# A change to a kernel

A Trainium2 kernel in raw Bass for eight cores. Each change is traced through the code before it is run; then its result is given, and at the end why.

## The inputs

From the reference program:

~~~python
kernel_name = 'mk_flamingo_gated_d4_seqx_r8_6dfb48'
~~~

The reference program's inputs, by name, type and shape, before any split over the cores:

~~~text
x: float32 [4, 512, 128]
ctx_1024: float32 [4, 77, 128]
mask_Bx1xSxS2_if1: int32 [4, 1, 512, 77]
mask_BxS2_bk0: bool [4, 77]
g_xattn: float32 [4]
g_ffn: float32 [4]
L0_xattn_qkv_w: float32 [384, 128]
L0_xattn_qkv_b: float32 [384]
L0_xattn_sa_out_w: float32 [128, 128]
L0_xattn_sa_out_b: float32 [128]
L0_xattn_in_proj_w: float32 [384, 128]
L0_xattn_in_proj_b: float32 [384]
L0_xattn_mha_out_w: float32 [128, 128]
L0_xattn_mha_out_b: float32 [128]
L0_xattn_lin1_w: float32 [512, 128]
L0_xattn_lin1_b: float32 [512]
L0_xattn_lin2_w: float32 [128, 512]
L0_xattn_lin2_b: float32 [128]
L0_xattn_ln1_g: float32 [128]
L0_xattn_ln1_b: float32 [128]
L0_xattn_ln2_g: float32 [128]
L0_xattn_ln2_b: float32 [128]
L0_xattn_ln3_g: float32 [128]
L0_xattn_ln3_b: float32 [128]
L0_ffn_gate_w: float32 [16, 128]
L0_ffn_gate_b: float32 [16]
L0_ffn_We1: float32 [16, 128, 64]
L0_ffn_be1: float32 [16, 64]
L0_ffn_We2: float32 [16, 64, 128]
L0_ffn_be2: float32 [16, 128]
L0_ffn_We3: float32 [16, 128, 64]
L0_ffn_be3: float32 [16, 64]
L0_ffn_ws1: float32 [128, 128]
L0_ffn_bs1: float32 [128]
L0_ffn_ws2: float32 [128, 128]
L0_ffn_bs2: float32 [128]
L0_ffn_ws3: float32 [128, 128]
L0_ffn_bs3: float32 [128]
L1_xattn_Wv: float32 [8, 8]
L1_xattn_Wk: float32 [8, 8]
L1_xattn_Wq: float32 [8, 8]
L1_xattn_Wo: float32 [128, 128]
L1_xattn_bo: float32 [128]
L1_ffn_gate_w: float32 [8, 128]
L1_ffn_gate_b: float32 [8]
L1_ffn_W1: float32 [8, 128, 512]
L1_ffn_b1: float32 [8, 512]
L1_ffn_W2: float32 [8, 512, 128]
L1_ffn_b2: float32 [8, 128]
L2_xattn_ln_x_w: float32 [128]
L2_xattn_ln_x_b: float32 [128]
L2_xattn_ln_l_w: float32 [128]
L2_xattn_ln_l_b: float32 [128]
L2_xattn_Wq: float32 [128, 512]
L2_xattn_Wkv: float32 [128, 1024]
L2_xattn_q_scale: float32 [64]
L2_xattn_k_scale: float32 [64]
L2_xattn_Wo: float32 [512, 128]
L2_xattn_ln_o_w: float32 [128]
L2_xattn_ln_o_b: float32 [128]
L2_ffn_gate_w: float32 [8, 128]
L2_ffn_expert_bias: float32 [8]
L2_ffn_w1: float32 [8, 128, 352]
L2_ffn_w2: float32 [8, 352, 128]
L2_ffn_w3: float32 [8, 128, 352]
L3_xattn_Wq1: float32 [128, 128]
L3_xattn_Wk1: float32 [128, 128]
L3_xattn_Wv1: float32 [128, 128]
L3_xattn_Wq2: float32 [128, 128]
L3_xattn_Wk2: float32 [128, 128]
L3_xattn_Wv2: float32 [128, 128]
L3_xattn_fc1_w: float32 [128, 128]
L3_xattn_fc1_b: float32 [128]
L3_xattn_fc2_w: float32 [128, 128]
L3_xattn_fc2_b: float32 [128]
L3_xattn_ln1_g: float32 [128]
L3_xattn_ln1_b: float32 [128]
L3_xattn_ln2_g: float32 [128]
L3_xattn_ln2_b: float32 [128]
L3_xattn_ln3_g: float32 [128]
L3_xattn_ln3_b: float32 [128]
L3_ffn_W_fc: float32 [512, 128]
L3_ffn_b_fc: float32 [512]
L3_ffn_A_fc: float32 [16, 128]
L3_ffn_B_fc: float32 [512, 16]
L3_ffn_W_proj: float32 [128, 512]
L3_ffn_b_proj: float32 [128]
L3_ffn_A_proj: float32 [16, 512]
L3_ffn_B_proj: float32 [128, 16]
~~~

## The kernel

This version passes the check below. Parts that the changes do not touch are left out, as marked.

~~~python
from contextlib import ExitStack
import concourse.bass as bass
from concourse import mybir
F32 = mybir.dt.float32
I32 = mybir.dt.int32
U8 = mybir.dt.uint8
U16 = mybir.dt.uint16
BF16 = mybir.dt.bfloat16
ALU = mybir.AluOpType
ACT = mybir.ActivationFunctionType
AX = mybir.AxisListType
P = 128
B, T, S2 = 4, 512, 77
NT = T // P
HALF = T // 2
CORES = 8
J = 2
OWN, OTHER = 0, 1
# ... lines 19 to 39 left out
PAIR_NORMS = ["l0_in", "l0_1", "l0_2", "l0_3", "l0_moe", "l1_in", "l1_moe"]
OWN_NORMS = ["l2_lat", "l2_out", "l2_moe", "l3_in", "l3_1"]
HALF_NORMS = ["l3_2", "l3_3", "l3_ffn"]
def starts(widths):
    out, at = {}, 0
# ... lines 45 to 49 left out
class Order:
    def __init__(self, *pair, own=()):
        self.pair, self.own = list(pair), list(own)
    def __call__(self, name, j=J - 1):
        if name in self.pair:
            return self.pair.index(name) * J + j + 1
        return len(self.pair) * J + self.own.index(name) + 1
# ... lines 57 to 59 left out
    def tag(self, ins):
        ins.then_inc(self.s, 1)
        self.n += 1
# ... lines 63 to 65 left out
    def link(self, ins):
        self.tag(ins)
        self.settle()
def flamingo_kernel(nc, x, ctx_t, ctx_k, attn_mask, key_mask, earlier, half, gates, blocks, cols, rows, consts, picks, own_values,
                    gate16, be2, l1_gate, l2_gate, We1, We2, We3, W1, W2, w1, w2, w3, A_fc, B_fc, A_proj, B_proj, out):
    with ExitStack() as ctx:
# ... lines 72 to 80 left out
        psum = ctx.enter_context(nc.psum_tensor("psum", [P, 8, 512], F32))
        def bank(j, k):
            return psum[:, 4 * j + k, :]
# ... lines 84 to 87 left out
        picks_sb = sb("picks_sb", [P, P + 8 + 8 * P], U16)
# ... lines 89 to 103 left out
        own_values_sb = sb("own_values_sb", [P, 2, 5 * P], U16)
# ... lines 105 to 108 left out
        def blk(name):
            return blocks_sb[:, BLOCKS.index(name), :]
        def col(name):
            i = COLS.index(name)
            return cols_sb[:, i:i + 1]
# ... lines 114 to 124 left out
        FA = [sb(f"FA{j}", [P, T]) for j in range(J)]
        FB = [sb(f"FB{j}", [P, T]) for j in range(J)]
        FC = [sb(f"FC{j}", [P, T]) for j in range(J)]
# ... lines 128 to 136 left out
        def take(n, rows_=P):
            a = arena[0:rows_, used[0]:used[0] + n]
            used[0] += n
            assert used[0] <= 15104, used[0]
            return a
# ... lines 142 to 149 left out
        loaded_l0 = sem("loaded_l0")
# ... lines 151 to 159 left out
        ROUNDS = [(0, 1), (B - 1, B - 2)]
# ... lines 161 to 164 left out
        def setup_pe(pe):
# ... lines 166 to 168 left out
            nc.tensor.matmul(psum[:, 1, 0:P], blk("l1_k"), blk("l1_q"), start=True, stop=True).then_inc(fold_prod, 1)
# ... lines 170 to 175 left out
        def setup_dve(dve):
            dve.wait_ge(loaded, 16 * len(FIRST_LOADS))
            nc.vector.tensor_tensor(qk_scale[:, :], col("l2_qs"), col("l2_ks"), ALU.mult).then_inc(setup_most, 1)
# ... lines 179 to 181 left out
            nc.vector.tensor_copy(blk("l1_q"), psum[:, 1, 0:P]).then_inc(folded, 1)
# ... lines 183 to 185 left out
            nc.vector.tensor_tensor(gated_bias[:, 1:2], col("l1_bo"), tg_sb[:, 1:2], ALU.mult).then_inc(folded, 1)
# ... lines 187 to 195 left out
        def stages_of(r):
            LAST = r == len(ROUNDS) - 1
            def rsem(name):
                return sem(f"{name}_{r}")
            norm_in = rsem("norm_in")
            norm_var = rsem("norm_var")
            norm_rstd = rsem("norm_rstd")
            norm_xn = rsem("norm_xn")
            norm_out = rsem("norm_out")
            norm_T = rsem("norm_T")
# ... lines 206 to 246 left out
            def dve_norm_stats(dve, ch, name, j):
                n = norm_tiles(name)
                dve.wait_ge(norm_in, norm(name, j))
                for t in range(n):
                    ch.tag(nc.vector.bn_stats(stats[j][:, t, :], norm_bank(name, j, 3)[:, t * P:(t + 1) * P]))
                ch.settle()
                for t in range(n):
                    ch.tag(nc.vector.bn_aggr(mv[j][:, t, :], stats[j][:, t, :]))
                ch.settle()
                if name == "l2_lat":
                    ins = nc.vector.tensor_scalar(var[j][:, 0:n], mv[j][:, 0:n, 1], 1.0 + EPS, EPS * EPS,
                                                  ALU.mult, ALU.add)
                else:
                    ins = nc.vector.tensor_scalar(var[j][:, 0:n], mv[j][:, 0:n, 1], EPS, None, ALU.add)
                ins.then_inc(norm_var, 1)
            def dve_norm_scale(dve, name, j):
                dve.wait_ge(norm_rstd, norm(name, j))
                for t in range(norm_tiles(name)):
                    nc.vector.tensor_scalar(XN[j][:, t, :], norm_bank(name, j, 3)[:, t * P:(t + 1) * P],
                                            mv[j][:, t, 0:1], rstd[j][:, t:t + 1],
                                            ALU.subtract, ALU.mult).then_inc(norm_xn, 1)
# ... lines 268 to 272 left out
            def pool_norm(pool, name, lanes=None):
                n = norm_tiles(name)
                for j in lanes or lanes_of(name):
                    pool.wait_ge(norm_var, norm(name, j))
                    nc.gpsimd.tensor_tensor(rstd[j][:, 0:n], var[j][:, 0:n], minus_half[:, 0:n], ALU.pow)\
                        .then_inc(norm_rstd, 1)
            def act_norm(act, name, buf, g=None, b=None, lanes=None):
                for j in lanes or lanes_of(name):
                    act.wait_ge(norm_out, norm(name, j))
                    dst = buf[j][:, :] if name in PAIR_NORMS else buf[OWN][:, tokens(j)]
                    src = norm_bank(name, j, 2)
                    if g is None:
                        ins = nc.scalar.activation(dst, src, ACT.Identity)
                    else:
                        ins = nc.scalar.activation(dst, src, ACT.Identity, bias=col(b), scale=col(g))
                    ins.then_inc(norm_T, 1)
            def first_max(ch, src, oh, mx, first, n, t):
                wide = [P, t, n]
                ch.link(nc.vector.tensor_reduce(mx, src, AX.X, ALU.max))
                ch.link(nc.vector.tensor_tensor(oh, src, mx.unsqueeze(2).to_broadcast(wide), ALU.is_equal))
                ch.link(nc.vector.tensor_tensor(oh, oh, first.unsqueeze(1).to_broadcast(wide), ALU.mult))
                ch.link(nc.vector.tensor_reduce(mx, oh, AX.X, ALU.max))
                ch.link(nc.vector.tensor_tensor(oh, oh, mx.unsqueeze(2).to_broadcast(wide), ALU.is_equal))
# ... lines 296 to 303 stand in the diff
            ctx_flat_made = rsem("ctx_flat_made")
            att_padded = rsem("att_padded")
            HU = 8
            FLAT = HU * S2
            CHUNKS = -(-FLAT // P)
            GROUP = 32
            UNITS_OF = {"l0": 2, "l1": 4}
            HEAD_DIM = {"l0": 16, "l1": 8}
            att_units = {"l0": [(j, t, 0) for j in range(J) for t in range(NT)],
                         "l1": [(j, 2 * tp + s, h) for j in range(J) for tp in range(NT // 2) for h in range(2)
                                for s in range(2)]}
# ... lines 315 to 326 stand in the diff
            k_heads = [take(2 * HU * S2) for _ in range(J)]
            ctx_flat = [take(CHUNKS * P) for _ in range(J)]
            v_flat = [take(CHUNKS * P).rearrange("p (c f) -> p c f", f=P) for _ in range(J)]
            mask_in = [FC[j][:, 0:NT * S2].bitcast(I32) for j in range(J)]
            blocked = [sb(f"blocked{j}", [P, NT * S2], BF16)[:, :] for j in range(J)]
            def flat_values(j):
                return psum[:, 4 * j:4 * j + 2, :].rearrange("p b n -> p (b n)")[:, 4 * P - P:4 * P + 4 * P]
            def pe_keys_values(j, keys, values):
                nc.tensor.matmul(bank(j, 0)[:, 0:S2], keys, ctxT[j][:, :], start=True, stop=True)
                for c in range(CHUNKS):
                    last = nc.tensor.matmul(flat_values(j)[:, c * P:(c + 1) * P], ctx_flat[j][:, c * P:(c + 1) * P],
                                            values, start=True, stop=True)
                return last
            def dve_own_values(j, layer):
                own = own_values_sb[:, ("l0", "l1").index(layer), :].bitcast(BF16)
                return nc.vector.tensor_tensor(v_flat[j].rearrange("p c f -> p (c f)"), flat_values(j), own, ALU.mult)
            def group_parts(layer, group):
# ... lines 344 to 351 stand in the diff
                return psum[:, 4:6, :].rearrange("p b n -> p (b n)")[:, 0:CHUNKS * P]
            def by_head(w):
# ... lines 354 to 379 stand in the diff
                        last = nc.tensor.transpose(turned_chunks()[:, c * P:(c + 1) * P],
                                                   weights[u % RING][:, c * P:(c + 1) * P], ident)
                    last.then_inc(att_turned, 1)
                def outputs_of(b):
                    j, t, _ = units[ub * b]
                    pe.wait_ge(att_moved, base + ub * (b + 1))
                    parts_of = [group_parts(layer, g) for g in range(P // GROUP)]
                    for i in range(max(len(chunks) for _, chunks in parts_of)):
                        for g, (half, chunks) in enumerate(parts_of):
                            if i < len(chunks):
                                rows_ = slice(g * GROUP, (g + 1) * GROUP)
                                w = weights_t[(b * ub // 2 + half) % 4]
                                last = nc.tensor.matmul(psum[rows_, 6 + j, t * P:(t + 2) * P],
                                                        v_flat[j][:, chunks[i], rows_], w[:, chunks[i], :],
# ... lines 394 to 416 stand in the diff
                if second_norm:
                    second_norm()
                for n in range(1, RING - 1):
                    exps(n)
                for n in range(len(units)):
                    u, g, s = base + n, n // 2, n % 2
                    if n + RING - 1 < len(units):
                        exps(n + RING - 1)
                    act.wait_ge(att_turned, u + 1)
                    if g >= 4:
                        act.wait_ge(att_pv, base + 2 * (g - 4) + 2)
                    nc.scalar.activation(weights_t[g % 4][:, :, s * P:(s + 1) * P],
                                         turned_chunks().rearrange("p (c q) -> p c q", q=P), ACT.Copy).then_inc(att_moved, 1)
                    if n in meanwhile:
# ... lines 431 to 482 stand in the diff
                for j in range(J):
                    pe_norm_in(pe, "l0_in", j, XT[j][:, :], 0 if r == 0 else None)
                if r == 0:
                    setup_pe(pe)
                    pe_keep_warm(bank(1, 2), 4)
                    setup_spread_pe(pe)
                    pe.wait_ge(setup_most, 3)
                for j in range(J):
                    pe_norm_out(pe, "l0_in", j)
                pe.wait_ge(folded, 1)
                for j in range(J):
                    pe.wait_ge(norm_T, norm("l0_in", j))
                    nc.tensor.matmul(bank(j, 3), blk("l0_v"), FA[j][:, :], start=True, stop=True).then_inc(l0_prod, 1)
                for j in range(J):
                    pe.wait_ge(l0_dve, l0_d("r1", j))
                    pe_norm_in(pe, "l0_1", j, FC[j][:, :], warm=2)
                pe.wait_ge(ctx_flat_made, J)
                pe.wait_ge(loaded_l0, 16 * len(L0_LOADS))
                for j in range(J):
                    pe_keys_values(j, blk("l0_k"), blk("l0_mv")).then_inc(l0_prod, 1)
                for j in range(J):
                    pe_norm_out(pe, "l0_1", j)
                for j in range(J):
                    pe.wait_ge(norm_T, norm("l0_1", j))
                    nc.tensor.matmul(bank(j, 3), blk("l0_q"), FA[j][:, :], start=True, stop=True).then_inc(l0_prod, 1)
                pe.wait_ge(l0_act, l0_a("q", 0))
# ... lines 509 to 515 stand in the diff
                    pe_norm_in(pe, "l0_2", j, FB[j][:, :])
                for j in range(J):
                    pe_norm_out(pe, "l0_2", j)
                for j in range(J):
                    pe.wait_ge(norm_T, norm("l0_2", j))
                    for c in range(4):
                        last = nc.tensor.matmul(bank(j, c), blk(f"l0_up{c}"), FA[j][:, :], start=True, stop=True)
                    last.then_inc(l0_prod, 1)
                for j in range(J):
                    pe.wait_ge(l0_act, l0_a("up", j))
# ... lines 526 to 529 left out
                for j in range(J):
                    pe.wait_ge(l0_dve, l0_d("r3", j))
                    pe_norm_in(pe, "l0_3", j, FB[j][:, :])
                for j in range(J):
                    pe_norm_out(pe, "l0_3", j)
            def l0_attn_act(act):
                act_norm(act, "l0_in", FA)
                for j in range(J):
                    act.wait_ge(l0_prod, l0_p("kv", j))
                    nc.scalar.activation(k_feat[j], bank(j, 0)[:, 0:S2], ACT.Identity, bias=col("l0_bk"))\
                        .then_inc(l0_act, 1)
                act_norm(act, "l0_1", FA, "ln1_g", "ln1_b")
                for j in range(J):
# ... lines 543 to 551 stand in the diff
                    for c in range(4):
                        last = nc.scalar.activation(hidden[j][:, c * T:(c + 1) * T], bank(j, c), ACT.Relu,
                                                    bias=col(f"l0_bup{c}"))
                    last.then_inc(l0_act, 1)
                act_norm(act, "l0_3", FA, "ln3_g", "ln3_b")
            def l0_attn_dve(dve, ch):
                for j in range(J):
                    dve_norm_stats(dve, ch, "l0_in", j)
                if r == 0:
# ... lines 561 to 569 left out
                for j in range(J):
                    dve.wait_ge(l0_prod, l0_p("sa", j))
                    nc.vector.scalar_tensor_tensor(FC[j][:, :], bank(j, 3), col("l0_bo"), FA[j][:, :],
                                                   ALU.add, ALU.add).then_inc(l0_dve, 1)
                dve_norm(dve, ch, "l0_1")
                def keys_values(j):
                    dve.wait_ge(l0_act, l0_a("k", j))
                    ch.tag(dve_own_values(j, "l0"))
                    nc.vector.tensor_tensor(k_heads[j][:, 0:HU * S2].rearrange("p (h s) -> p h s", s=S2),
                                            k_feat[j].unsqueeze(1).to_broadcast([P, HU, S2]),
# ... lines 580 to 588 stand in the diff
                for j in range(J):
                    dve.wait_ge(l0_prod, l0_p("down", j))
                    nc.vector.scalar_tensor_tensor(FB[j][:, :], bank(j, 0), col("l0_bdown"), FA[j][:, :],
                                                   ALU.add, ALU.add).then_inc(l0_dve, 1)
                dve_norm(dve, ch, "l0_3")
                for j in range(J):
                    dve.wait_ge(norm_T, norm("l0_3", j))
                    nc.vector.scalar_tensor_tensor(XT[j][:, :], FA[j][:, :], tg_sb[:, 0:1], XT[j][:, :],
                                                   ALU.mult, ALU.add).then_inc(x_new, 1)
            def l0_attn_pool(pool):
                pool_norm(pool, "l0_in")
                pool.wait_ge(ctx_in, 16 * 2 * J * (r + 1))
                for j in range(J):
                    nc.gpsimd.memset(ctx_flat[j][:, FLAT:], 0.0)
                    nc.gpsimd.tensor_copy(by_head(ctx_flat[j][:, 0:FLAT]),
                                          ctxT[j][:, :].unsqueeze(1).to_broadcast([P, HU, S2])).then_inc(ctx_flat_made, 1)
# ... lines 605 to 608 left out
            route_e = rsem("route_e")
            route_x = rsem("route_x")
# ... lines 611 to 630 left out
            def route_centre(ch, name, logits, n, js=PAIR):
# ... lines 632 to 636 left out
                for j, s in zip(js, src):
                    nc.vector.tensor_tensor(logit[j][:, :, 0:n], s, route_max[j].unsqueeze(2).to_broadcast(wide),
                                            ALU.subtract).then_inc(route_e, 1)
# ... lines 640 to 693 left out
            PAIRS = 8
            l0m_prod = rsem("l0m_prod")
            l0m_p = Order("gate", "turn", "y")
            l0m_route = rsem("l0m_route")
            l0m_ct = rsem("l0m_ct")
            l0m_early = rsem("l0m_early")
            l0m_pair = rsem("l0m_pair")
            l0m_mid = rsem("l0m_mid")
            l0m_front = rsem("l0m_front")
            l0m_silu = rsem("l0m_silu")
            l0m_hid = rsem("l0m_hid")
            l0m_back = rsem("l0m_back")
            l0m_units = [(p, j) for p in range(PAIRS) for j in range(J)]
            l0m_ahead = l0m_units[:L0_EARLY] + [(PAIRS, j) for j in range(J)]
            def l0_moe_pe(pe):
# ... lines 709 to 714 left out
                for j in range(J):
                    pe.wait_ge(norm_T, norm("l0_moe", j))
                    pe_logits(pe, bank(j, 2), FA[j], gate16_sb[:, :], 16).then_inc(l0m_prod, 1)
# ... lines 718 to 724 left out
                for v, (p, j) in enumerate(l0m_ahead):
                    if v == L0_EARLY:
                        for i in range(J):
                            pe.wait_ge(l0m_route, i + 1)
                            pe_turn_combine(pe, bank(i, 2), i, 16).then_inc(l0m_prod, 1)
# ... lines 730 to 732 left out
                for j in range(J):
                    pe.wait_ge(l0m_mid, len(l0m_ahead) - J + j + 1)
                    nc.tensor.matmul(bank(j, 3), blk("l0_s2"), m0_hid[j], start=True, stop=False).then_inc(l0m_back, 1)
# ... lines 736 to 756 left out
                pe_keys_values(0, blk("l1_q"), blk("l1_v")).then_inc(l1_prod, 1)
                back(len(l0m_units) - 1)
            def l0_moe_act(act):
                act_norm(act, "l0_moe", FA)
                route_exp(act, "l0", 16)
                for v, (p, j) in enumerate(l0m_ahead):
                    if v == L0_EARLY:
                        for i in range(J):
                            act.wait_ge(l0m_prod, l0m_p("turn", i))
                            nc.scalar.activation(combine_f[i], turned(bank(i, 2), 16), ACT.Copy)
                            nc.scalar.activation(combine_t[i], turned(bank(i, 2), 16), ACT.Copy).then_inc(l0m_ct, 1)
# ... lines 768 to 771 left out
                    nc.scalar.activation(m0_lin[j], bank(j, 1), ACT.Identity,
                                         bias=col(f"be3_{p}" if p < PAIRS else "bs3")).then_inc(l0m_pair, 1)
                for u, (p, j) in enumerate(l0m_units):
                    if u >= L0_EARLY:
                        act.wait_ge(l0m_front, u + 1)
                        act.wait_ge(l0m_hid, u - J + 1)
                        nc.scalar.activation(m0_gate[j], bank(j, 0), ACT.Silu, bias=col(f"be1_{p}")).then_inc(l0m_silu, 1)
            def l0_moe_dve(dve, ch):
# ... lines 780 to 802 left out
                for u, (p, j) in enumerate(l0m_units):
# ... lines 804 to 815 left out
                    nc.vector.tensor_tensor(m0_hid[j], bank(j, 2), mid, ALU.mult).then_inc(l0m_hid, 1)
                for j in range(J):
                    dve.wait_ge(l0m_back, len(l0m_units) + j + 1)
                    nc.vector.scalar_tensor_tensor(XT[j][:, :], bank(j, 3), tg_sb[:, 4:5], XT[j][:, :],
                                                   ALU.mult, ALU.add).then_inc(x_new, 1)
            def l0_moe_pool(pool):
                pool_norm(pool, "l0_moe")
                for v, (p, j) in enumerate(l0m_ahead):
                    pool.wait_ge(l0m_pair, v + 1)
                    dst = m0_early[v] if p < PAIRS else m0_hid[j]
                    nc.gpsimd.tensor_tensor(dst, m0_gate[j], m0_lin[j], ALU.mult).then_inc(l0m_mid, 1)
# ... lines 827 to 833 stand in the diff
                return eng.tensor_tensor(k_heads[j].rearrange("p (h s) -> p h s", s=S2),
                                         k_feat[j].unsqueeze(1).to_broadcast([P, 16, S2]),
                                         const("heads8").unsqueeze(2).to_broadcast([P, 16, S2]), ALU.mult)
# ... lines 837 to 847 stand in the diff
                                               ALU.mult, ALU.add).then_inc(x_new, 1)
            def l1_attn_pe(pe):
                for j in range(J):
                    pe.wait_ge(x_new, x_blk("l0_moe", j))
                    pe_norm_in(pe, "l1_in", j, XT[j][:, :], warm=12)
                    if j == 0:
                        pe_keys_values(1, blk("l1_q"), blk("l1_v")).then_inc(l1_prod, 1)
                def normed(j):
# ... lines 856 to 858 left out
                    pe.wait_ge(norm_T, norm("l1_in", j))
                    pe.wait_ge(l1_dve, j + 1)
                def second_batch():
                    normed(1)
                    pe.wait_ge(l1_keys, 1)
                normed(0)
                if not LAST:
                    att_pe(pe, "l1", FA, second_batch)
                    for j in range(J):
                        l1_out_pe(pe, j)
                    return
# ... lines 870 to 890 stand in the diff
                def values(j):
                    dve_norm_scale(dve, "l1_in", j)
                    dve.wait_ge(l1_act, l1_a("k", j))
                    return dve_own_values(j, "l1")
                ch.tag(values(0))
                l1_head_keys(nc.vector, 0).then_inc(l1_dve, 1)
                def second_batch():
                    values(1).then_inc(l1_dve, 1)
# ... lines 899 to 906 stand in the diff
            def l1_attn_pool(pool):
# ... lines 908 to 914 stand in the diff
            l1m_p = Order("gate", own=("count", "turn"))
            l1m_route = rsem("l1m_route")
            logits_kept[r] = l1m_route
            l1m_r = Order("logits", own=("chosen", "combine"))
            l1m_ct = sem("l1m_ct")
            l1m_front = sem("l1m_front")
            l1m_act = sem("l1m_act")
            l1m_back = sem("l1m_back")
# ... lines 923 to 930 left out
            before = sb("before", [P, 2, NT + 1, E8])
# ... lines 932 to 944 left out
            def l1_gate_pe(pe):
# ... lines 946 to 951 left out
                for j in PAIR:
                    pe.wait_ge(norm_T, norm("l1_moe", j))
                    pe_logits(pe, route_bank(j), FA[j], l1_gate_sb[:, :], E8).then_inc(l1m_prod, 1)
# ... lines 955 to 958 left out
            def l1_moe_pe(pe):
                pe.wait_ge(loaded_later, 16 * len(LATER_LOADS))
                pe.wait_ge(norm_T, norm("l1_moe", OWN))
                pe_logits(pe, psum[:, 6, :], FA[OWN], l1_gate_sb[:, :], E8).then_inc(l1m_prod, 1)
# ... lines 963 to 997 left out
                pe.wait_ge(x_new, x_blk("l1_attn", OTHER))
# ... lines 999 to 1002 left out
                pe.wait_ge(norm_T, norm("l1_moe", OTHER))
                pe_logits(pe, route_bank(OTHER), FA[OTHER], l1_gate_sb[:, :], E8).then_inc(l1m_prod, 1)
# ... lines 1005 to 1025 left out
            def l1_moe_act(act):
                for e in range(E8):
# ... lines 1028 to 1030 left out
                    for c in range(4):
                        last = nc.scalar.activation(m1_hid[e % 2][:, c * T:(c + 1) * T], psum[:, c, :], ACT.Relu,
                                                    bias=col(f"l1_b1_{e}_{c}"))
# ... lines 1034 to 1038 left out
                    if e == 2:
                        act.wait_ge(route_e, route("l1"))
# ... lines 1041 to 1045 left out
                    if 1 <= e <= EARLY:
                        act.wait_ge(l1m_back, e)
                        nc.scalar.activation(m1_out[e - 1], psum[:, 6 + (e - 1) % 2, :], ACT.Identity,
                                             bias=col(f"l1_b2_{e - 1}")).then_inc(l1m_early, 1)
                    if e == 1:
                        act_norm(act, "l1_moe", FA, lanes=(OTHER,))
            def l1_keep_logits(dve, j, dst_bank):
                dve.wait_ge(l1m_prod, l1m_p("gate", j))
                at = ROUNDS[r][j] * NT
# ... lines 1055 to 1061 left out
            def l1_moe_dve(dve, ch):
# ... lines 1063 to 1073 left out
                nc.vector.tensor_tensor(l, l, m.unsqueeze(2).to_broadcast(wide), ALU.subtract).then_inc(route_e, 1)
                dve.wait_ge(route_x, route("l1"))
# ... lines 1076 to 1082 left out
                dve.sem_inc(l1m_route, 1)
# ... lines 1084 to 1107 left out
                for e in range(E8):
# ... lines 1109 to 1114 left out
                    dst = FB[j][:, :] if e == 0 else m1_part[e % 2]
# ... lines 1116 to 1141 left out
            EXPS = 6
# ... lines 1143 to 1200 left out
            def l2_attn_pe(pe):
                j = OWN
                for h in range(2):
                    pe.wait_ge(x_new, x_blk("l1_moe", h))
# ... lines 1205 to 1255 left out
                def scores(m):
                    p, kc = m // KC, m % KC
                    if kc == 0 and p >= 1:
                        pe.wait_ge(l2_qt, p + 1)
                    for e in range(2):
                        if m >= 2:
                            pe.wait_ge(l2_e, 2 * (m - 2) + e + 1)
                        else:
                            pe.wait_ge(l2_qt, 2 * m + e + 1)
                        r = slice(HD * e, HD * e + HD)
                        nc.tensor.matmul(psum[0:key_rows(kc), 2 * (m % 2) + e, :], k_t[r, p, key_cols(kc)], q_t[r, p, :],
                                         start=True, stop=True).then_inc(l2_s, 1)
# ... lines 1268 to 1315 left out
            def l2_attn_act(act):
                j = OWN
                act.wait_ge(cn_out, 1)
                nc.scalar.activation(kv_ctx[:, :], psum[:, 5, 0:S2], ACT.Identity, bias=col("l2_xb"),
                                     scale=col("l2_xg")).then_inc(cn_T, 1)
# ... lines 1321 to 1349 left out
                for n in range(2 * STEPS):
# ... lines 1351 to 1353 left out
                    if n >= EXPS:
                        before = n - EXPS
                        act.wait_ge(l2_o, before + 1)
                        act.wait_ge(l2_added, added(before // (2 * KC), before // 2 % KC, before % 2))
# ... lines 1358 to 1360 left out
                    nc.scalar.activation(p_t[n % EXPS][0:k, :], psum[0:k, n % 4, :], ACT.Exp,
                                         bias=shift[:, :] if kc < 4 else shift_ctx[:, :],
                                         scale=k_inv[0:k, kc, h:h + 1]).then_inc(l2_e, 1)
                for h in range(2):
                    act.wait_ge(l2_y, h + 1)
                    nc.scalar.activation(FA[j][:, tokens(h)], projected(h), ACT.Copy).then_inc(l2_yT, 1)
# ... lines 1367 to 1376 left out
            def context_norm_end(dve):
                dve.wait_ge(cn_rstd, 1)
                nc.vector.tensor_scalar(ctx_tok[:, :], ctx_tok[:, :], ctx_mv[:, 0:1], ctx_rstd[:, :],
                                        ALU.subtract, ALU.mult).then_inc(cn_xn, 1)
            def l2_attn_dve(dve, ch):
                j = OWN
                dve_norm(dve, ch, "l2_lat")
                for t in range(NT):
                    dve.wait_ge(l2_qsq, t + 1)
                    nc.vector.tensor_reduce(q_len[:, t, :], q_sq[t % 2].rearrange("p (h d) -> p h d", d=HD),
                                            AX.X, ALU.add).then_inc(l2_qred, 1)
# ... lines 1388 to 1405 left out
                nc.vector.reciprocal(k_inv[0:S2, 4, :], k_inv[0:S2, 4, :]).then_inc(l2_kscale, 1)
# ... lines 1407 to 1519 left out
            def l2_moe_pe(pe):
# ... lines 1521 to 1527 left out
                pe_logits(pe, psum[:, 4, :], FA[j], l2_gate_sb[:, :], E8).then_inc(l2m_prod, 1)
# ... lines 1529 to 1538 left out
                def front(n):
# ... lines 1540 to 1545 left out
                    at = slice(c * P, c * P + m)
# ... lines 1547 to 1570 left out
            def l2_moe_act(act):
# ... lines 1572 to 1576 left out
                nc.scalar.activation(combine_t[j][0:3 * E8, :], turned(psum[:, 5, :], E8), ACT.Copy).then_inc(l2m_ct, 1)
# ... lines 1578 to 1583 left out
            def l2_moe_dve(dve, ch):
# ... lines 1585 to 1594 left out
                def scale_input(e):
# ... lines 1596 to 1598 left out
                    nc.vector.tensor_tensor(m2_x[e % 2], psum[:, 4 + e % 2, :], FA[j][:, :], ALU.mult).then_inc(l2m_x, 1)
# ... lines 1600 to 1667 left out
            def l3_attn_pe(pe):
# ... lines 1669 to 1690 left out
                def scores(t):
                    if t >= 2:
                        pe.wait_ge(s3_exp, t - 1)
                    k = (t + 1) * P
                    dst, identity = psum[:, t % 2, :], picks_sb[:, 0:P].bitcast(BF16)
                    nc.tensor.matmul(dst[:, 0:k], identity, hidden_keys[:, 0:k], start=True, stop=False)
                    nc.tensor.matmul(dst[:, t * P:k], identity, later_keys, start=False, stop=False)
                    nc.tensor.matmul(dst[:, 0:k], fb[:, t * P:k], fc[:, 0:k], start=False, stop=True).then_inc(s3_score, 1)
# ... lines 1699 to 1739 left out
                nc.tensor.matmul(mine_bank[1][:, 0:1], blk("l3_q2"), token0, start=True, stop=True).then_inc(l3_prod, 1)
# ... lines 1741 to 1803 left out
            def l3_attn_dve(dve, ch):
# ... lines 1805 to 1819 left out
                def centre(t):
                    dve.wait_ge(s3_score, t + 1)
                    if t >= 3:
                        dve.wait_ge(s3_exp, t - 2)
                    ch.link(nc.vector.tensor_reduce(s3_m[t % 3], psum[:, t % 2, 0:(t + 1) * P], AX.X, ALU.max))
                    nc.vector.tensor_scalar(s3_m[t % 3], s3_m[t % 3], -INV_SQRT8, None, ALU.mult).then_inc(s3_max, 1)
# ... lines 1826 to 1944 left out
        L0_LOADS = [block_loads("l0_q", "l1_q"), (own_values_sb[:, :, :], own_values), block_loads("l1_v", "l2_q0")]
# ... lines 1946 to 1963 left out
        SP, PE, ACTIVATION, DVE, POOL = range(5)
# ... lines 1965 to 2064 left out
def kernel(**inputs):
# ... lines 2066 to 2089 left out
    for core in range(CORES):
        own = core * B // CORES
# ... lines 2092 to 2106 left out
~~~

## The check

Each version is built for the chip and then run in the instruction-level simulator with its race detector on. The run must end, and the outputs must be finite and agree with the reference within bounds. A version can fail by a data race, a semaphore race, a deadlock, NaN or inf, wrong values, a read of memory that it has not written, or a refusal by the build. The simulator fills memory that was never written with NaN and refuses most reads of bytes that still belong to an earlier tile.

## Change 1, to the kernel above

~~~diff
--- before.py
+++ after.py
@@ -296,8 +296,6 @@
             att_scores = rsem("att_scores")
             att_centred = rsem("att_centred")
             att_exps = rsem("att_exps")
-            att_inv = rsem("att_inv")
-            att_normed = rsem("att_normed")
             att_turned = rsem("att_turned")
             att_moved = rsem("att_moved")
             att_pv = rsem("att_pv")
@@ -315,12 +313,14 @@
             att_base = {"l0": 0, "l1": len(att_units["l0"])}
             used[0] = 0
             RING = 4
+            SUM_LAG = 5
+            att_slot = {"l0": 0, "l1": len(att_units["l0"]) + SUM_LAG}
             weights = [take(CHUNKS * P) for _ in range(RING)]
             weights_t = [take(CHUNKS * 2 * P).rearrange("p (c q) -> p c q", q=2 * P) for _ in range(4)]
             k_feat = [take(S2) for _ in range(J)]
             row_max = [take(HU) for _ in range(RING)]
-            row_sum = [take(HU) for _ in range(RING)]
-            row_inv = [take(HU) for _ in range(RING)]
+            recips = [take(T) for _ in range(J)]
+            own_ones = take(CHUNKS * P).rearrange("p (c f) -> p c f", f=P)
             ATT_END = used[0]
             KEPT = 15104 - J * (2 * HU * S2 + 2 * CHUNKS * P)
             used[0] = max(ATT_END, KEPT)
@@ -344,8 +344,15 @@
                 wide = GROUP // HEAD_DIM[layer] * S2
                 half, g = (0, group) if layer == "l0" else divmod(group, 2)
                 return half, range(g * wide // P, ((g + 1) * wide - 1) // P + 1)
-            def score_banks(u):
-                return psum[:, 2 * (u % 2):2 * (u % 2) + 2, 0:4 * S2].rearrange("p b (h s) -> p b h s", s=S2)
+            def score_banks(slot):
+                return psum[:, 2 * (slot % 2):2 * (slot % 2) + 2, 0:4 * S2].rearrange("p b (h s) -> p b h s", s=S2)
+            def sums_of(layer, slot):
+                n, units = slot - SUM_LAG, att_units[layer]
+                if n < 0 or (layer == "l1" and units[n][2] == 0):
+                    return []
+                return [n] if layer == "l0" else [n - 2, n]
+            def spread_sums(slot):
+                return psum[:, 2 * (slot % 2), 4 * S2:4 * S2 + P]
             def by_bank(w):
                 return w.rearrange("p (b h s) -> p b h s", b=2, s=S2)
             def turned_chunks():
@@ -354,26 +361,48 @@
                 return w.rearrange("p (h s) -> p h s", s=S2)
             def att_pe(pe, layer, Q, second_batch, meanwhile={}):
                 units, base, ub = att_units[layer], att_base[layer], UNITS_OF[layer]
+                def slot(n):
+                    if n >= 2:
+                        pe.wait_ge(att_centred, att_slot[layer] + n - 1)
+                    for m in sums_of(layer, n):
+                        last = sums(n, m)
+                    if n < len(units):
+                        last = scores(n)
+                    elif not sums_of(layer, n):
+                        return
+                    last.then_inc(att_scores, 1)
+                def sums(n, m):
+                    half = units[m][2]
+                    pe.wait_ge(att_moved, base + m + 1)
+                    parts_of = [(g, group_parts(layer, g)) for g in range(P // GROUP)]
+                    parts_of = [(g, chunks) for g, (of, chunks) in parts_of if layer == "l0" or of == half]
+                    w, at = weights_t[(base + m) // 2 % 4], slice(m % 2 * P, (m % 2 + 1) * P)
+                    for i in range(max(len(chunks) for _, chunks in parts_of)):
+                        for g, chunks in parts_of:
+                            if i < len(chunks):
+                                rows_ = slice(g * GROUP, (g + 1) * GROUP)
+                                last = nc.tensor.matmul(spread_sums(n)[rows_, :], own_ones[:, chunks[i], rows_],
+                                                        w[:, chunks[i], at], start=(i == 0), stop=(i == len(chunks) - 1))
+                    return last
                 def scores(n):
                     j, t, half = units[n]
-                    u = base + n
                     if layer == "l0" and n == len(units) // J:
                         pe.wait_ge(l0_act, l0_a("q", 1))
-                    if n >= 2:
-                        pe.wait_ge(att_centred, u - 1)
-                    for q in range(2):
-                        h = half * HU + 4 * q
-                        dst = psum[:, 2 * (u % 2) + q, 0:4 * S2]
-                        if layer == "l1":
-                            nc.tensor.matmul(dst, picks_sb[:, 0:P].bitcast(BF16),
+                    dst = [psum[:, 2 * (n % 2) + q, 0:4 * S2] for q in range(2)]
+                    if layer == "l1":
+                        for q in range(2):
+                            nc.tensor.matmul(dst[q], picks_sb[:, 0:P].bitcast(BF16),
                                              blocked[j][:, t * S2:(t + 1) * S2].unsqueeze(1).to_broadcast([P, 4, S2]),
                                              start=True, stop=False)
-                        last = nc.tensor.matmul(dst, Q[j][:, t * P:(t + 1) * P], k_heads[j][:, h * S2:(h + 4) * S2],
+                    for q in range(2):
+                        h, dim = half * HU + 4 * q, HEAD_DIM[layer]
+                        own = slice(h * dim, (h + 4) * dim)
+                        last = nc.tensor.matmul(dst[q], Q[j][own, t * P:(t + 1) * P], k_heads[j][own, h * S2:(h + 4) * S2],
                                                 start=(layer == "l0"), stop=True)
-                    last.then_inc(att_scores, 1)
+                    return last
                 def turn(n):
                     u = base + n
-                    pe.wait_ge(att_normed, u + 1)
+                    pe.wait_ge(att_exps, u + 1)
                     if n >= 1:
                         pe.wait_ge(att_moved, u)
                     for c in range(CHUNKS):
@@ -394,23 +423,24 @@
                                                         start=(i == 0), stop=(i == len(chunks) - 1))
                     last.then_inc(att_pv, ub)
                 for n in range(RING):
-                    scores(n)
+                    slot(n)
                 second_batch()
                 pe.wait_ge(att_padded, 1 if layer == "l0" else 2)
                 for n in range(len(units)):
-                    if n + RING < len(units):
-                        scores(n + RING)
+                    slot(n + RING)
                     turn(n)
                     if n >= ub and n % ub == 0:
                         outputs_of(n // ub - 1)
                     if n in meanwhile:
                         meanwhile[n]()
+                slot(len(units) + RING)
                 outputs_of(len(units) // ub - 1)
+                pe.wait_ge(att_centred, att_slot[layer] + len(units) + SUM_LAG)
             def att_act(act, layer, scale, second_norm=None, meanwhile={}):
                 units, base = att_units[layer], att_base[layer]
                 def exps(n):
                     u = base + n
-                    act.wait_ge(att_centred, u + 1)
+                    act.wait_ge(att_centred, att_slot[layer] + n + 1)
                     w = weights[u % RING][:, 0:FLAT]
                     nc.scalar.activation(w, w, ACT.Exp, scale=scale).then_inc(att_exps, 1)
                 exps(0)
@@ -431,52 +461,58 @@
                         meanwhile[n]()
             def att_dve(dve, ch, layer, second_batch, meanwhile={}):
                 units, base = att_units[layer], att_base[layer]
-                def centre(n):
-                    j, t, half = units[n]
-                    u = base + n
-                    w, m = weights[u % RING][:, 0:FLAT], row_max[u % RING]
-                    s = score_banks(u)
-                    dve.wait_ge(att_scores, u + 1)
-                    if n >= RING:
-                        dve.wait_ge(att_turned, u - RING + 1)
-                    ch.link(nc.vector.tensor_reduce(m.rearrange("p (b h) -> p b h", b=2), s, AX.X, ALU.max))
-                    nc.vector.tensor_tensor(by_bank(w), s, m.rearrange("p (b h) -> p b h", b=2).unsqueeze(3)
-                                            .to_broadcast([P, 2, 4, S2]), ALU.subtract).then_inc(att_centred, 1)
-                centre(0)
-                centre(1)
+                def slot(n):
+                    live = n < len(units)
+                    if not live and not sums_of(layer, n):
+                        dve.sem_inc(att_centred, 1)
+                        return
+                    dve.wait_ge(att_scores, att_slot_count(layer, n))
+                    for m in sums_of(layer, n)[-1:]:
+                        j, t, _ = units[m]
+                        last = nc.vector.reciprocal(recips[j][:, t * P:(t + 1) * P], spread_sums(n))
+                        if live:
+                            ch.tag(last)
+                    if live:
+                        u = base + n
+                        w, m = weights[u % RING][:, 0:FLAT], row_max[u % RING]
+                        s = score_banks(n)
+                        if n >= RING:
+                            dve.wait_ge(att_turned, u - RING + 1)
+                        ch.link(nc.vector.tensor_reduce(m.rearrange("p (b h) -> p b h", b=2), s, AX.X, ALU.max))
+                        last = nc.vector.tensor_tensor(by_bank(w), s, m.rearrange("p (b h) -> p b h", b=2).unsqueeze(3)
+                                                       .to_broadcast([P, 2, 4, S2]), ALU.subtract)
+                    last.then_inc(att_centred, 1)
+                slot(0)
+                slot(1)
                 second_batch()
-                for n in range(len(units)):
-                    u = base + n
-                    if n + 2 < len(units):
-                        centre(n + 2)
-                    dve.wait_ge(att_exps, u + 1)
-                    ch.link(nc.vector.tensor_reduce(row_sum[u % RING], by_head(weights[u % RING][:, 0:FLAT]), AX.X, ALU.add))
-                    if n >= RING:
-                        dve.wait_ge(att_normed, u - RING + 1)
-                    nc.vector.reciprocal(row_inv[u % RING], row_sum[u % RING]).then_inc(att_inv, 1)
+                for n in range(2, len(units) + SUM_LAG):
+                    slot(n)
                     if n in meanwhile:
                         meanwhile[n]()
-            def att_pool(pool, layer, meanwhile={}):
+            def att_slot_count(layer, n):
+                before = att_base[layer] + sum(1 for k in range(len(att_units["l0"]), att_slot["l1"])
+                                               if layer == "l1" and sums_of("l0", k))
+                tail = sum(1 for k in range(len(att_units[layer]), n + 1) if sums_of(layer, k))
+                return before + min(n + 1, len(att_units[layer])) + tail
+            def heads_dve(dve, layer, j):
+                dve.wait_ge(att_pv, att_base[layer] + len(att_units[layer]) // J * (j + 1))
+                dve.wait_ge(att_centred, att_slot[layer] + len(att_units[layer]) // J * (j + 1) + SUM_LAG)
+                return nc.vector.tensor_tensor(FC[j][:, :], psum[:, 6 + j, :], recips[j], ALU.mult)
+            def att_pool(pool, layer):
+                own = own_values_sb[:, ("l0", "l1").index(layer), :].bitcast(BF16)
+                pool.wait_ge(loaded_l0, 16 * len(L0_LOADS))
+                nc.gpsimd.tensor_copy(own_ones.rearrange("p c f -> p (c f)"), own)
                 for u in range(RING):
                     last = nc.gpsimd.memset(weights[u][:, FLAT:], 0.0)
                 last.then_inc(att_padded, 1)
-                for u in range(att_base[layer], att_base[layer] + len(att_units[layer])):
-                    pool.wait_ge(att_inv, u + 1)
-                    w = by_head(weights[u % RING][:, 0:FLAT])
-                    nc.gpsimd.tensor_tensor(w, w, row_inv[u % RING].unsqueeze(2).to_broadcast([P, HU, S2]), ALU.mult)\
-                        .then_inc(att_normed, 1)
-                    if u - att_base[layer] in meanwhile:
-                        meanwhile[u - att_base[layer]]()
-            def att_halves(layer):
-                return att_base[layer] + len(att_units[layer])
             x_new = rsem("x_new")
             x_blk = Order("l0_attn", "l0_moe", "l1_attn", "l1_moe", "l2_attn", "l2_moe", own=("l3_attn", "l3_ffn"))
             l0_prod = rsem("l0_prod")
             l0_p = Order("sa", "kv", "q", "mo", "up", "down")
             l0_act = rsem("l0_act")
-            l0_a = Order("k", "q", "ca", "up")
+            l0_a = Order("k", "q", "up")
             l0_dve = rsem("l0_dve")
-            l0_d = Order("r1", "kv", "r2", "r3")
+            l0_d = Order("r1", "kv", "ca", "r2", "r3")
             used[0] = 0
             hidden = [take(4 * T) for _ in range(J)]
             def l0_attn_pe(pe):
@@ -509,7 +545,9 @@
                 pe.wait_ge(l0_dve, l0_d("kv", 0))
                 att_pe(pe, "l0", FB, lambda: pe.wait_ge(l0_dve, l0_d("kv", 1)))
                 for j in range(J):
-                    pe.wait_ge(l0_act, l0_a("ca", j))
+                    pe.wait_ge(l0_dve, l0_d("ca", j))
+                    if r == 0 and j == 0:
+                        nc.tensor.matmul(bank(0, 3)[:, 0:1], blk("l0_mo"), col("l0_bmv"), start=True, stop=True)
                     nc.tensor.matmul(bank(j, 2), blk("l0_mo"), FC[j][:, :], start=True, stop=True).then_inc(l0_prod, 1)
                 for j in range(J):
                     pe.wait_ge(l0_dve, l0_d("r2", j))
@@ -543,9 +581,6 @@
                     act.wait_ge(l0_prod, l0_p("q", j))
                     nc.scalar.activation(FB[j][:, :], bank(j, 3), ACT.Identity, bias=col("l0_bq")).then_inc(l0_act, 1)
                 att_act(act, "l0", 0.25)
-                for j in range(J):
-                    act.wait_ge(att_pv, att_halves("l0"))
-                    nc.scalar.activation(FC[j][:, :], psum[:, 6 + j, :], ACT.Identity, bias=col("l0_bmv")).then_inc(l0_act, 1)
                 act_norm(act, "l0_2", FA, "ln2_g", "ln2_b")
                 for j in range(J):
                     act.wait_ge(l0_prod, l0_p("up", j))
@@ -580,9 +615,13 @@
                                             const("heads16").unsqueeze(2).to_broadcast([P, HU, S2]), ALU.mult)\
                         .then_inc(l0_dve, 1)
                 keys_values(0)
-                att_dve(dve, ch, "l0", lambda: keys_values(1))
+                att_dve(dve, ch, "l0", lambda: keys_values(1),
+                        {len(att_units["l0"]) // J + SUM_LAG: lambda: heads_dve(dve, "l0", 0).then_inc(l0_dve, 1)})
+                heads_dve(dve, "l0", 1).then_inc(l0_dve, 1)
                 for j in range(J):
                     dve.wait_ge(l0_prod, l0_p("mo", j))
+                    if r == 0 and j == 0:
+                        ch.link(nc.vector.tensor_tensor(col("l0_bmo"), bank(0, 3)[:, 0:1], col("l0_bmo"), ALU.add))
                     nc.vector.scalar_tensor_tensor(FB[j][:, :], bank(j, 2), col("l0_bmo"), FA[j][:, :],
                                                    ALU.add, ALU.add).then_inc(l0_dve, 1)
                 dve_norm(dve, ch, "l0_2")
@@ -827,7 +866,7 @@
             l1_prod = rsem("l1_prod")
             l1_p = Order("kv", "o")
             l1_act = rsem("l1_act")
-            l1_a = Order("k", "ca")
+            l1_a = Order("k")
             l1_dve = rsem("l1_dve")
             l1_keys = rsem("l1_keys")
             def l1_head_keys(eng, j):
@@ -837,11 +876,8 @@
             def l1_out_bank(j):
                 return psum[:, 4, :] if LAST and j == OTHER else bank(j, 2) if not LAST else psum[:, 6, :]
             def l1_out_pe(pe, j):
-                pe.wait_ge(l1_act, l1_a("ca", j))
+                pe.wait_ge(l1_dve, J + j + 1)
                 nc.tensor.matmul(l1_out_bank(j), blk("l1_o"), FC[j][:, :], start=True, stop=True).then_inc(l1_prod, 1)
-            def l1_heads_act(act, j):
-                act.wait_ge(att_pv, att_base["l1"] + len(att_units["l1"]) // J * (j + 1))
-                nc.scalar.activation(FC[j][:, :], psum[:, 6 + j, :], ACT.Copy).then_inc(l1_act, 1)
             def l1_add_dve(dve, j):
                 dve.wait_ge(l1_prod, l1_p("o", j))
                 nc.vector.scalar_tensor_tensor(XT[j][:, :], l1_out_bank(j), tg_sb[:, 1:2], XT[j][:, :],
@@ -870,21 +906,16 @@
                 def own_norm_in():
                     pe.wait_ge(x_new, x_blk("l1_attn", OWN))
                     pe_norm_in(pe, "l1_moe", OWN, XT[OWN][:, :])
-                att_pe(pe, "l1", FA, second_batch, {10: lambda: l1_out_pe(pe, OWN), 12: own_norm_in,
+                att_pe(pe, "l1", FA, second_batch, {11: lambda: l1_out_pe(pe, OWN), 13: own_norm_in,
                                                     15: lambda: pe_norm_out(pe, "l1_moe", OWN)})
             def l1_attn_act(act):
                 for j in range(J):
                     act.wait_ge(l1_prod, l1_p("kv", j))
                     nc.scalar.activation(k_feat[j], bank(j, 0)[:, 0:S2], ACT.Copy).then_inc(l1_act, 1)
                 act_norm(act, "l1_in", FA, lanes=(0,))
-                att_act(act, "l1", 1.0 / float(P) ** 0.5, lambda: act_norm(act, "l1_in", FA, lanes=(1,)),
-                        {9: lambda: l1_heads_act(act, OWN)} if LAST else {})
+                att_act(act, "l1", 1.0 / float(P) ** 0.5, lambda: act_norm(act, "l1_in", FA, lanes=(1,)),)
                 if LAST:
-                    l1_heads_act(act, OTHER)
                     act_norm(act, "l1_moe", FA, lanes=(OWN,))
-                else:
-                    for j in range(J):
-                        l1_heads_act(act, j)
             def l1_attn_dve(dve, ch):
                 for j in range(J):
                     dve_norm_stats(dve, ch, "l1_in", j)
@@ -899,8 +930,11 @@
                     for j in range(J):
                         ch.tag(nc.vector.tensor_scalar(XT[j][:, :], XT[j][:, :], gated_bias[:, 1:2], None, ALU.add))
                 att_dve(dve, ch, "l1", second_batch,
-                        {11: lambda: l1_add_dve(dve, OWN), 13: lambda: dve_norm_stats(dve, ch, "l1_moe", OWN),
-                         14: lambda: dve_norm_scale(dve, "l1_moe", OWN)} if LAST else {})
+                        {13: lambda: heads_dve(dve, "l1", 0).then_inc(l1_dve, 1)} | (
+                            {15: lambda: l1_add_dve(dve, OWN),
+                         17: lambda: dve_norm_stats(dve, ch, "l1_moe", OWN),
+                         19: lambda: dve_norm_scale(dve, "l1_moe", OWN)} if LAST else {}))
+                heads_dve(dve, "l1", 1).then_inc(l1_dve, 1)
                 if not LAST:
                     for j in range(J):
                         l1_add_dve(dve, j)
@@ -908,7 +942,9 @@
                 pool_norm(pool, "l1_in")
                 pool.wait_ge(l1_act, l1_a("k", 1))
                 l1_head_keys(nc.gpsimd, 1).then_inc(l1_keys, 1)
-                att_pool(pool, "l1", {13: lambda: pool_norm(pool, "l1_moe", (OWN,))} if LAST else {})
+                att_pool(pool, "l1")
+                if LAST:
+                    pool_norm(pool, "l1_moe", (OWN,))
             E8 = 8
             EARLY = 7
             l1m_prod = rsem("l1m_prod")
~~~

### Trace

1. The hunks, in order.
 - Semaphores `att_inv` and `att_normed` go.
 - `SUM_LAG = 5` and `att_slot` (l0: 0, l1: 13) arrive. The arena drops `row_sum` and `row_inv` and gains `recips` and `own_ones`.
 - Helpers `sums_of` and `spread_sums` (bank 0 or 2, columns 308 to 435) arrive.
 - `att_pe` works in slots, adds sum matmuls, contracts only the rows of four heads, and turns after `att_exps`.
 - `att_act` waits on slot counts. `att_dve` takes reciprocals from PSUM. `att_pool` only copies `own_ones` and clears the pads.
 - Heads move from ACT to DVE. `l0_a`, `l0_d`, `l1_a` and the `l1_dve` counts follow.
 - `l0_bmv` is folded into `l0_bmo` through bank 3.
 - The last round's callback indices move, and its Pool norm follows `att_pool`.

2. Arena: weights 4·640 = 2560, `weights_t` 4·1280 = 5120, `k_feat` 154, `row_max` 32, `recips` 1024, `own_ones` 640, in all 9530. `KEPT` = 15104 − 2·(1232 + 1280) = 10080. `max(ATT_END, KEPT)` stays 10080, and the takes after it end at 15104, so the assertion holds.

3. Slot counts in l0. Eight units give PE slots 0 to 3, then 4 to 11, then 12, which is 13. DVE runs slots 0, 1 and 2 to 12. Sums occupy slots 5 to 12, so every slot increments both semaphores. `att_slot_count("l0", 12)` = 8 + 5 = 13, and the final PE wait is 13. These agree.

4. Slot counts in l1. Sixteen units give slots 0 to 20. Half 1 units are 2, 3, 6, 7, 10, 11, 14, 15, so sums fall in slots 7, 8, 11, 12, 15, 16, 19, 20. Slots 17 and 18 are empty: PE returns, and DVE runs `dve.sem_inc(att_centred, 1)`. `before` = 8 + 5 = 13. At slot 19 DVE waits for 13 + 16 + 2 = 31, and PE has given 31. At slot 20 it is 32 on both sides. The last `att_centred` value is 34, as PE and `heads_dve` expect.

5. Can the bare `sem_inc` stand in for an engine completion? The Trainium skill's PSUM page says a sequencer instruction waits only for dispatch of earlier ones. Slot 16's reciprocal carries increment 30, and slots 17 and 18 may add theirs first. PE slot 18 waits for 30 and then does nothing. PE slot 19 waits for 31 and writes bank 2, last read in slot 15: with both bare increments counted, 31 still needs 29 completions, which include slot 15. Slot 20 waits for 32 and writes bank 0, read in slot 16. With slot 16 unfinished the count cannot pass 31, since slot 19 completes behind it. So memory is safe. The wait for 30 can nevertheless be met by either increment, and whether the detector treats increments of one engine as ordered is not shown. This stays open.

6. PSUM slot reuse. PE slot n waits for slot n−2 before touching that parity. `spread_sums` ends at column 436, inside the bank. The sums end before `start=True` scores in the same bank, and that flag clears bits, not data. DVE reads only after `att_scores`, which covers both. In l1 the two halves write different quadrants, so their groups are independent.

7. Row slicing. In l0 the rows are 0:64 and 64:128. In l1 `h*8` gives 0, 32, 64, 96 with 32 rows each, all legal starts. Each head's keys are nonzero only there by `heads16` or `heads8`. The two row tiles write different banks q. In l1 both mask matmuls with K=128 come first and open the groups that these close. The full contraction and the slice add the same terms.

8. `own_ones`. Pool waits for `loaded_l0`, copies bf16 into the arena, then the four memsets follow, the last one incrementing `att_padded`. The Pool queue is strict FIFO per core. PE waits for `att_padded` before slot 5, the first sum. The l1 copy is behind `l1_a("k", 1)`, which PE reaches after the l0 expert work and `back`. Pool no longer paces l1 in round 0, but its next norms depend on x after attention.

9. `weights_t` overwrite. ACT at l1 n=8 waits for `att_pv` ≥ 10, given by `outputs_of(0)` on PE n=4. Sums for units 0 and 2 sit in slot 7 (PE n=3), units 1 and 3 in slot 8 (PE n=4), before those outputs. At n=12 the wait is 14, met by `outputs_of(1)` at PE n=8, after slots 11 and 12. Matmuls complete in order, so the old readers are done. The index `(base+m)//2 % 4` equals ACT's `g % 4`, because base 8 adds four.

10. Deadlock in l0. PE slot 5 waits for `att_moved` 1, turned at n=0. ACT first runs `exps(3)`, which needs DVE slot 3, whose scores are already issued. At DVE slot 9 `heads_dve(0)` needs `att_pv` 4 and `att_centred` 9. `outputs_of(1)` is issued at PE n=6, before which PE slots 9 and 10 wait, of DVE's slots, only for 7 and 8. ACT at PE n=6 needs `exps(6)`, already centred. It closes.

11. Deadlock in the last l1 round. DVE heads after slot 13 need `att_pv` 16, given at PE n=8. PE n=11 waits for `l1_dve` 3, the heads' increment after `l1_head_keys` and `values(1)`. DVE slot 15 needs turn 11, issued before that callback, and then `l1_add_dve` feeds PE n=13. Stats at DVE 17 follow `own_norm_in`. PE slot 19 precedes `pe_norm_out`, and DVE slot 19 precedes the scale, with Pool free for the reciprocal root. All advance. The norm's bank lines are left out, but the x_new wait puts slot 15's DVE reads before the norm input.

12. Reciprocals and heads. `recips[j]` columns use unit m's t, the same for n−2 and n. Each sum includes exp of 0, so it is at least 1. `heads_dve` has one PSUM input (bank 6+j) and one SBUF input. It waits for 9 and 13 in l0 and for 26 and 34 in l1, covering the last reciprocal of lane j. Rows with unnormalised weights times the reciprocal give the old quotient.

13. Bias fold. PE writes bank 3 column 0 after its final `att_centred` wait. DVE reads it after `l0_p("mo", 0)`, which follows in PE order. `ch.link` settles before `l0_bmo` is used. It happens once, at r = 0, and round 1 reads the updated column. `FC` bitcasts 308 columns to I32 masks, so FC is fp32 and `l0_mo` already pairs with fp32 data; `col` as fp32 matches. The former bias was added to the heads in FC before the `l0_mo` matmul, so W·bmv equals the former contribution.

14. Order counts: ACT gives k, q, up; DVE gives r1, kv, ca, r2, r3 in that order. PE's l1 output waits for `J + j + 1`, matching heads as increments 3 and 4.

15. Every data path, space total and wait cycle closes. The riskiest new point is the empty slots' `sem_inc` beside slot 16's completion increment; `pe.wait_ge(att_centred, att_slot[layer] + n - 1)` at slots 19 and 20 keeps the memory safe. The forecast is a pass, with a semaphore race as the main alternative.

Verdict before the run: it passes the check (chance of passing: 62 in 100).

### Result

The version failed with a semaphore race.

~~~text
SemaphoreRace: Activation (I-3425) waits for semaphore $120 att_centred_0 >= 29, which can be met by DVE (I-4636) (incremented it to 29) and also by DVE (I-4639) (incremented it to 31), DVE (I-4640) (incremented it to 32): on hardware the wait may pass after either.
~~~

## Trying a fix

Activation's wait for `att_centred_0` >= 29 is `exps(15)` in l1: 13 + 15 + 1. Slot 15's subtraction makes 29 and slot 16's reciprocal 30. The 31 and 32 are the bare `dve.sem_inc(att_centred, 1)` of empty slots 17 and 18. Step 5 raised these increments for PE only and missed this wait. DVE reaches them after waiting for slot 16's sums, which PE issues once `att_centred` is 28, that is slot 14. Nothing there needs slot 15 finished, so a bare increment can be the one that satisfies 29 while `weights` is still being written. The repair can order each bare increment after all earlier completions. A DVE wait directly in front of it does so at its only printed place and keeps every count; dropping the increments would renumber several waits.

~~~diff
--- before.py
+++ after.py
@@ -465,4 +465,5 @@
                     live = n < len(units)
                     if not live and not sums_of(layer, n):
+                        dve.wait_ge(att_centred, att_slot[layer] + n)
                         dve.sem_inc(att_centred, 1)
                         return
~~~

Slot 17 now waits for 30 and slot 18 for 31, so every bare increment follows the increments that the waits for 29, 30 and 31 count. The new waits need only earlier DVE work, which is already issued, so they add no cycle, and totals stay 13 and 34. The main remaining risk is a second fault hidden so far, likely in the last round's callbacks, whose norm bank lines are left out, or in the bias fold. A pass is likely. Chance of passing: 82 in 100.

The patched version passed the check.

The pass confirms that the counter's increments are now ordered; it does not show the callbacks or the bias fold correct on other inputs, and the patched version was not run on a chip. The patch cures the fault: DVE cannot pass slot 17 until slot 16's reciprocal is complete. The forecast's "every bare increment follows" is false for 31: slot 17's own bare increment makes that count.

## Why change 1 failed

The deciding rule is the Trainium skill's, on its page "PSUM — Partial Sum Buffer" under "Engine vs sequencer instructions": a semaphore op waits for earlier work to be dispatched, not completed. Before the change, each count of `att_centred` rode on a DVE subtract, so a count implied the subtracts before it. A chip could be harmed: ACT may take the exp of weights slot 23 % 4 = 3 while DVE is still writing it.

The trace in hindsight. Step 5 found the right lines but closed too widely. It tested PE slots 19 and 20, whose bank arithmetic holds, and wrote "So memory is safe". Another engine waiting on the semaphore was never tested: `act.wait_ge(att_centred, att_slot[layer] + n + 1)` with n = 15. Subtracting the two bare increments leaves 27, which does not force slot 15's completion. Step 5 also left the detector's treatment open, although the rule it had cited already leaves the bare increments unordered with unfinished completions. Step 15 then called every path closed, against step 5's own open point.

Step 10 also has a wrong number. In l0 `ub` is 2, so `outputs_of(n // ub - 1)` issues `outputs_of(1)` at PE n = 4, not n = 6. Its no-deadlock conclusion stands, since PE slot 8 there waits, of DVE's slots, only for slot 6, and the patched version passed with these lines unchanged.

To carry over. When a change adds a bare engine-side `sem_inc` to a counter that completions also raise, check every wait on that counter, on every engine. A bare increment that the wait does not count is safe when it is ordered after the wait, or after the increments that the wait counted. When it is ordered after neither and can stand in for an increment that the wait counts, it races, even where the count arithmetic still forces the completion that the memory needs.
